# A change to a kernel

A Trainium2 kernel in Tile for eight cores. Each change is traced through the code before it is run; then its result is given, and at the end why.

## The inputs

From the reference program:

~~~python
kernel_name = 'mk_flamingo_gated_d1_seqx_r8_244991'
~~~

The reference program's inputs, by name, type and shape, before any split over the cores:

~~~text
x: bfloat16 [2, 512, 128]
ctx_768: bfloat16 [2, 154, 96]
g_xattn: bfloat16 [1]
g_ffn: bfloat16 [1]
L0_xattn_Wq: bfloat16 [128, 128]
L0_xattn_bq: bfloat16 [128]
L0_xattn_Wk: bfloat16 [96, 128]
L0_xattn_bk: bfloat16 [128]
L0_xattn_Wv: bfloat16 [96, 128]
L0_xattn_bv: bfloat16 [128]
L0_xattn_Wo: bfloat16 [128, 128]
L0_xattn_bo: bfloat16 [128]
L0_ffn_gate_w: bfloat16 [128, 8]
L0_ffn_w1: bfloat16 [8, 128, 512]
L0_ffn_b1: bfloat16 [8, 512]
L0_ffn_w2: bfloat16 [8, 512, 128]
L0_ffn_b2: bfloat16 [8, 128]
~~~

## The kernel

This version passes the check below.

~~~python
from concourse import mybir
BF = mybir.dt.bfloat16
F16 = mybir.dt.float16
F32 = mybir.dt.float32
AF = mybir.ActivationFunctionType
OP = mybir.AluOpType
AX = mybir.AxisListType
ET = mybir.EngineType
def input_shard_spec():
    return {
        "x": ("core_a", ("core_b", "hbm"), None),
        "ctx_768": ("core_a", None, None),
    }
def kernel(tc, ins, outs):
    nc = tc.nc
    out = outs[0]
    pe, dve, act, pool, sp = nc.tensor, nc.vector, nc.scalar, nc.gpsimd, nc.sync
    with tc.sbuf_pool(name="sb", bufs=1) as sb, tc.psum_pool(name="ps", bufs=1) as ps:
        def S(shape, dt, name):
            return sb.tile(shape, dt, name=name)
        def P(shape, dt, name, bank):
            return ps.tile(shape, dt, name=name, offset=bank * 2048)
        ident = S([128, 128], BF, "ident")
        onesb = S([128, 128], BF, "onesb")
        cmat = S([128, 128], BF, "cmat")
        x_s = S([128, 128], BF, "x_s")
        c_s = S([77, 192], BF, "c_s")
        wk = S([97, 128], BF, "wk")
        wv = S([97, 128], BF, "wv")
        wq = S([128, 128], BF, "wq")
        wo = S([128, 128], BF, "wo")
        bq = S([128, 128], BF, "bq")
        tie = S([128, 8], BF, "tie")
        bo = S([128, 1], BF, "bo")
        gw = S([128, 8], BF, "gw")
        g2 = S([128, 2], BF, "g2")
        w1 = S([128, 8, 512], BF, "w1")
        w2 = S([128, 8, 4, 128], BF, "w2")
        b1z = S([128, 512], BF, "b1z")
        b2z = S([128, 128], BF, "b2z")
        eps = S([128, 1], F32, "eps")
        cT = S([97, 256], BF, "cT")
        Vm = S([128, 4, 160], F16, "Vm")
        Vr = S([128, 4, 32], F16, "Vr")
        OM = S([128, 160], F16, "OM")
        OR = S([128, 32], F16, "OR")
        ohP = S([128, 4, 32], F16, "ohP")
        mask = S([128, 4], F32, "mask")
        mr = S([128, 4], F32, "mr")
        mrd = S([128, 32], F32, "mrd")
        mh = S([128, 16], F32, "mh")
        okm = S([128, 128], BF, "okm")
        okr = S([128, 1], F32, "okr")
        ok = S([128, 1], BF, "ok")
        fl = S([1, 1], mybir.dt.int32, "fl")
        acc = S([128, 128], BF, "mine")
        w1_d = ins["L0_ffn_w1"].rearrange("e d h -> d e h")
        w2_d = ins["L0_ffn_w2"].rearrange("e (p c) d -> p e (c d)", c=4)
        Km = [S([128, 128], F16, f"Km{j}") for j in range(4)]
        Pm12 = S([128, 4, 256], BF, "Pm12")
        Pm = [S([128, 4, 128], BF, f"Pm{j}")[:] for j in (0, 3, 4)]
        Pm[1:1] = [Pm12[:, :, 0:128], Pm12[:, :, 128:256]]
        sc = float(8 ** -0.5)
        M = S([128, 264], F16, "M")
        KR = S([128, 16, 32], F16, "KR")
        with tc.manual_schedule(engines={ET.PE, ET.Activation, ET.DVE, ET.Pool, ET.SP}):
            act.preload_act_table_set("natural_log_exp_and_others")
            dve.memset(onesb[:], 1.0)
            dve.memset(bq[:], 0.0)
            sp.dma_start(out=x_s[:], in_=ins["x"][0, :, :])
            sp.dma_start(out=wq[:], in_=ins["L0_xattn_Wq"][:, :])
            sp.dma_start(out=c_s[:], in_=ins["ctx_768"][0, :, :].rearrange("(p t) d -> p (t d)", t=2))
            sp.dma_start(out=wk[0:96, :], in_=ins["L0_xattn_Wk"][:, :])
            sp.dma_start(out=wk[96:97, :], in_=ins["L0_xattn_bk"][:].unsqueeze(0))
            sp.dma_start(out=g2[:, 0:1], in_=ins["g_xattn"][:].unsqueeze(0).to_broadcast([128, 1]))
            sp.dma_start(out=g2[:, 1:2], in_=ins["g_ffn"][:].unsqueeze(0).to_broadcast([128, 1]))
            sp.dma_start(out=wv[0:96, :], in_=ins["L0_xattn_Wv"][:, :])
            sp.dma_start(out=wo[:], in_=ins["L0_xattn_Wo"][:, :])
            pool.affine_select(ident[:], onesb[:], pattern=[[-1, 128]], compare_op=OP.is_equal, fill=0.0, base=0, channel_multiplier=1)
            pool.dma_start(out=bq[0:1, :], in_=ins["L0_xattn_bq"][:].unsqueeze(0))
            pool.dma_start(out=wv[96:97, :], in_=ins["L0_xattn_bv"][:].unsqueeze(0))
            pool.memset(b1z[:], -1e30)
            pool.dma_start(out=gw[:], in_=ins["L0_ffn_gate_w"][:, :])
            pool.dma_start(out=bo[:], in_=ins["L0_xattn_bo"][:].unsqueeze(1))
            for g in range(4):
                (sp, pool)[g % 2].dma_start(out=b1z[34 * g : 34 * g + 2, :], in_=ins["L0_ffn_b1"][2 * g : 2 * g + 2, :])
            pool.memset(OR[:], 0.0)
            for g in range(4):
                pool.memset(OR[32 * g : 32 * g + 26, 8 * g : 8 * g + 8], 1.0)
            for e in range(8):
                pool.memset(tie[:, e : e + 1], -e * 2.0**-31)
            pool.memset(b2z[:], 0.0)
            pool.memset(ohP[:], 0.0)
            for i in range(2):
                e = slice(4 * i, 4 * i + 4)
                sp.dma_start(out=w1[:, e, :], in_=w1_d[:, e, :])
                sp.dma_start(out=w2[:, e, :, :].rearrange("p e c d -> p e (c d)"), in_=w2_d[:, e, :])
            dve.memset(eps[:], 1e-5)
            dve.memset(cT[:], 0.0)
            dve.memset(cT[96:97, 0:128], 1.0)
            dve.memset(cT[96:97, 128:256].rearrange("p (g k) -> p g k", g=4)[:, :, 0:26], 1.0)
            dve.memset(Vm[:], 0.0)
            dve.memset(OM[:], 0.0)
            dve.memset(OM[:].rearrange("p (j f) -> p j f", f=40)[:, :, 0:8], 1.0)
            dve.tensor_reduce(mask[:], ident[:].rearrange("p (q j d) -> p j q d", q=4, j=4), AX.XY, OP.add)
            dve.tensor_reduce(mh[:], ident[:].rearrange("p (h d) -> p h d", h=16), AX.X, OP.add)
            dve.tensor_reduce(mr[:], ident[:].rearrange("p (r k) -> p r k", r=4), AX.X, OP.add)
            dve.tensor_copy(mrd[:].rearrange("p (r d) -> p r d", r=4), mr[:].unsqueeze(2).to_broadcast([128, 4, 8]))
            act.activation(cmat[:], ident[:], AF.Copy, bias=-1.0 / 128)
            act.activation(M[:, 0:128], ident[:], AF.Copy, bias=-1.0 / 128)
            act.activation(M[:, 136:264], ident[:], AF.Copy)
            def dummy(k, t):
                for _ in range(k):
                    pe.matmul(t, lhsT=onesb[:], rhs=onesb[:])
            def dummy_cols(k, t):
                for _ in range(k):
                    for q in range(4):
                        pe.matmul(t[32 * q : 32 * q + 32, :], lhsT=onesb[:, 0:32], rhs=onesb[:], skip_group_check=True)
            p_R = P([128, 4, 128], F32, "p_R", 4)
            p_d = p_R[:, 0, :]
            dummy(16, p_d)
            p_xT = P([128, 128], BF, "p_xT", 0)
            pe.transpose(p_xT[:], x_s[:], ident[:])
            st1 = S([128, 6], F32, "st1")
            ag1 = S([128, 2], F32, "ag1")
            dve.bn_stats(st1[:], x_s[:])
            dve.bn_aggr(ag1[:], st1[:])
            xT = S([128, 128], BF, "xT")
            act.activation(xT[:], p_xT[:], AF.Copy)
            p_cs = P([128, 128], F32, "p_cs", 3)
            dummy(2, p_d)
            pe.matmul(p_cs[:], lhsT=onesb[:], rhs=wq[:])
            ln1 = S([128, 1], F32, "ln1")
            rs1 = S([128, 1], F32, "rs1")
            act.activation(ln1[:], ag1[:, 1:2], AF.Ln, bias=eps[:])
            csm = S([128, 128], F32, "csm")
            dve.tensor_tensor(csm[:], p_cs[:], ag1[:, 0:1].to_broadcast([128, 128]), OP.mult)
            act.activation(rs1[:], ln1[:], AF.Exp, scale=-0.5)
            p_XW = P([128, 128], F32, "p_XW", 2)
            dummy(1, p_d)
            pe.matmul(p_XW[:], lhsT=xT[:], rhs=wq[:])
            p_cT = P([96, 160], BF, "p_cT", 1)
            pe.transpose(p_cT[:, 0:77], c_s[:, 0:96], ident[0:77, 0:77])
            pe.transpose(p_cT[:, 80:157], c_s[:, 96:192], ident[0:77, 0:77])
            XW = S([128, 128], F16, "XW")
            dve.tensor_tensor(XW[:], p_XW[:], csm[:], OP.subtract)
            dg1 = S([128, 128], F16, "dg1")
            dve.tensor_scalar(dg1[:], ident[:], rs1[:], None, OP.mult)
            dve.memset(KR[:, :, 26:32], 0.0)
            ga = S([128, 2], F32, "ga")
            gsn = S([128, 2], F32, "gsn")
            gt = S([128, 2], F32, "gt")
            ge = S([128, 2], F32, "ge")
            gd = S([128, 2], F32, "gd")
            gr = S([128, 2], F32, "gr")
            gn = S([128, 2], F32, "gn")
            cTv = p_cT[:].rearrange("p (t k) -> p t k", t=2)
            act.activation(cT[0:96, 0:128].rearrange("p (t k) -> p t k", t=2), cTv[:, :, 0:64], AF.Copy)
            act.activation(
                cT[0:96, 128:256].rearrange("p (g k) -> p g k", g=4)[:, :, 0:26].rearrange("p g (t k) -> p g t k", t=2),
                cTv[:, :, 64:77].unsqueeze(1).to_broadcast([96, 4, 2, 13]),
                AF.Copy,
            )
            p_Q = P([128, 128], F32, "p_Q", 5)
            p_K = P([128, 128], F32, "p_K", 7)
            p_V = P([128, 288], F32, "p_V", 6)
            dummy(5, p_d)
            pe.matmul(p_K[:], lhsT=wk[:], rhs=cT[:, 0:128], skip_group_check=True)
            pe.matmul(p_Q[:], lhsT=bq[:], rhs=onesb[:], start=True, stop=False)
            pe.matmul(p_Q[:], lhsT=XW[:], rhs=dg1[:], start=False, stop=True)
            pe.matmul(p_V[:, 256:288], lhsT=wk[:], rhs=cT[:, 128:160], skip_group_check=True)
            QT = S([128, 128], F16, "QT")
            act.activation(QT[:], p_Q[:], AF.Copy)
            def keys(j):
                dve.scalar_tensor_tensor(Km[j][:], p_K[:], 1.0, mask[:, j : j + 1].to_broadcast([128, 128]), OP.mult, OP.mult)
            keys(0)
            act.activation(ga[:], g2[:], AF.Abs)
            act.activation(ge[:], ga[:], AF.Exp, scale=-2.0)
            p_S = P([128, 4, 512], F32, "p_S", 0)
            def scores(*js):
                for j in js:
                    for q in range(4):
                        s = slice(32 * q, 32 * q + 32)
                        pe.matmul(p_S[:, q, 128 * j : 128 * j + 128], lhsT=Km[j][s, 0:128], rhs=QT[s, :])
            def exp(p, *js):
                out_p = Pm12[:] if js == (1, 2) else Pm[js[0]]
                act.activation(out_p, p, AF.Exp, scale=sc)
            def values(j, p_Z, p_O):
                if j < 4:
                    kw = dict(start=j == 0, stop=j == 3, skip_group_check=True)
                    for q in range(4):
                        s = slice(32 * q, 32 * q + 32)
                        pe.matmul(p_Z[s, :], lhsT=OM[:, 32 * j : 32 * j + 32], rhs=Pm[j][:, q, :], **kw)
                    for q in range(4):
                        s = slice(32 * q, 32 * q + 32)
                        pe.matmul(p_O[s, :], lhsT=Vm[:, q, 32 * j : 32 * j + 32], rhs=Pm[j][:, q, :], **kw)
                else:
                    kw = dict(start=False, stop=False, skip_group_check=True)
                    for c in range(4):
                        s = slice(32 * c, 32 * c + 32)
                        pe.matmul(p_Z[s, :], lhsT=OR[:], rhs=Pm[4][:, c, :], **kw)
                    for c in range(4):
                        s = slice(32 * c, 32 * c + 32)
                        pe.matmul(p_O[s, :], lhsT=Vr[:, c, :], rhs=Pm[4][:, c, :], **kw)
            woT = S([128, 128], BF, "woT")
            WoM = S([128, 264], F16, "WoM")
            bog = S([128, 128], F16, "bog")
            Mlo = S([128, 8], BF, "Mlo")
            WoMlo = S([128, 8], BF, "WoMlo")
            dummy(3, p_d)
            scores(0)
            exp(p_S[:, :, 0:128], 0)
            dve.scalar_tensor_tensor(
                KR[:, :, 0:26],
                p_V[:, 256:282].unsqueeze(1).to_broadcast([128, 16, 26]),
                1.0,
                mh[:].unsqueeze(2).to_broadcast([128, 16, 26]),
                OP.mult,
                OP.mult,
            )
            for c in range(4):
                pe.matmul(p_R[:, c, :], lhsT=KR[:, 4 * c : 4 * c + 4, :], rhs=QT[:])
            p_d2 = p_Q[:]
            pe.matmul(p_V[:, 0:128], lhsT=cT[:, 0:128], rhs=wv[:], skip_group_check=True)
            pe.matmul(p_V[:, 128:256], lhsT=cT[:, 128:256], rhs=wv[:], skip_group_check=True)
            exp(p_R[:], 4)
            for j in (1, 2, 3):
                keys(j)
            dve.tensor_copy(
                Vm[:].rearrange("p q (j f) -> p q j f", f=40)[:, :, :, 0:8],
                p_V[:, 0:128].rearrange("p (q j d) -> p q j d", q=4, j=4),
            )
            dve.scalar_tensor_tensor(
                Vr[:],
                p_V[:, 128:256].rearrange("p (c f) -> p c f", c=4),
                1.0,
                mrd[:].unsqueeze(1).to_broadcast([128, 4, 32]),
                OP.mult,
                OP.mult,
            )
            dummy(1, p_d2)
            pe.matmul(p_d2, lhsT=onesb[0:32, :], rhs=onesb[0:32, :])
            scores(1, 2, 3)
            exp(p_S[:, :, 128:384], 1, 2)
            exp(p_S[:, :, 384:512], 3)
            p_oT = P([128, 136], F32, "p_oT", 7)
            pe.matmul(p_oT[:, 0:128], lhsT=wo[:], rhs=ident[:], skip_group_check=True)
            pe.matmul(p_oT[:, 128:136], lhsT=cmat[:], rhs=gw[:], skip_group_check=True)
            dve.tensor_copy(woT[:], p_oT[:, 0:128])
            dve.tensor_scalar(M[:, 128:136], p_oT[:, 128:136], 0.5, None, OP.mult)
            dve.tensor_scalar(gsn[:], g2[:], 0.0, 2.0, OP.is_ge, OP.mult)
            dve.tensor_scalar(gd[:], ge[:], 1.0, None, OP.add)
            dve.scalar_tensor_tensor(Mlo[:], p_oT[:, 128:136], 0.5, M[:, 128:136], OP.mult, OP.subtract)
            dve.tensor_scalar(gn[:], ge[:], -1.0, 1.0, OP.mult, OP.add)
            dve.reciprocal(gr[:], gd[:])
            dve.scalar_tensor_tensor(gn[:], gsn[:], -1.0, gn[:], OP.add, OP.mult)
            dve.tensor_tensor(gt[:], gn[:], gr[:], OP.mult)
            pool.tensor_tensor(bog[:], bo[:].to_broadcast([128, 128]), gt[:, 0:1].to_broadcast([128, 128]), OP.mult)
            pool.dma_start(out=b2z[0:8, :], in_=ins["L0_ffn_b2"][:, :])
            p_Z = P([128, 128], F32, "p_Z", 6)
            p_O = P([128, 128], F32, "p_O", 5)
            p_dw = P([128, 128], F32, "p_dw", 4)[:]
            values(0, p_Z, p_O)
            values(4, p_Z, p_O)
            p_wm = P([128, 264], F32, "p_wm", 7)
            pe.matmul(p_wm[:], lhsT=woT[:], rhs=M[:], start=True, stop=False, skip_group_check=True)
            pe.matmul(p_wm[:, 128:136], lhsT=woT[:], rhs=Mlo[:], start=False, stop=True, skip_group_check=True)
            dummy(4, p_dw)
            dve.tensor_scalar(WoM[:], p_wm[:], gt[:, 0:1], None, OP.mult)
            dve.scalar_tensor_tensor(WoMlo[:], p_wm[:, 128:136], gt[:, 0:1], WoM[:, 128:136], OP.mult, OP.subtract)
            values(1, p_Z, p_O)
            values(2, p_Z, p_O)
            values(3, p_Z, p_O)
            kw = dict(start=False, stop=False, skip_group_check=True)
            def prefix(n):
                p_C = P([128, 128], F32, "p_C" + n, 7)
                p_X = P([128, 136], F32, "p_X" + n, 4)
                for t, c in ((p_C, slice(0, 128)), (p_X, slice(128, 264))):
                    pe.matmul(t[:], lhsT=xT[:], rhs=M[:, c], start=True, stop=False, skip_group_check=True)
                    pe.matmul(t[:], lhsT=bog[:], rhs=M[:, c], **kw)
                pe.matmul(p_X[:, 0:8], lhsT=xT[:], rhs=Mlo[:], **kw)
                pe.matmul(p_X[:, 0:8], lhsT=onesb[:], rhs=tie[:], **kw)
                pe.matmul(p_X[:, 0:8], lhsT=bog[:], rhs=Mlo[:], **kw)
                p_CT = P([128, 128], F32, "p_CT" + n, 0)
                pe.matmul(p_CT[:], lhsT=M[:, 0:128], rhs=xT[:], start=True, stop=False)
                pe.matmul(p_CT[:], lhsT=M[:, 0:128], rhs=bog[:], start=False, stop=False)
                return p_C, p_X, p_CT
            def rest(n, oT, p_C, p_X, p_CT):
                main = n == ""
                p_h = [P([128, 4, 128], F32, f"p_h{i}{n}", i) for i in range(1, 4)]
                pe.matmul(p_C[:], lhsT=oT[:], rhs=WoM[:, 0:128], start=False, stop=True, skip_group_check=True)
                pe.matmul(p_X[:], lhsT=oT[:], rhs=WoM[:, 128:264], **kw)
                pe.matmul(p_X[:, 0:8], lhsT=oT[:], rhs=WoMlo[:], start=False, stop=True, skip_group_check=True)
                pe.matmul(p_CT[:], lhsT=WoM[:, 0:128], rhs=oT[:], start=False, stop=True)
                if main:
                    dummy(9, p_h[2][:, 0, :])
                sq = S([128, 128], F32, f"sq{n}")
                ssq = S([128, 1], F32, f"ssq{n}")
                ln2 = S([128, 1], F32, f"ln2{n}")
                rs2 = S([128, 1], F32, f"rs2{n}")
                rs2h = S([128, 1], F16, f"rs2h{n}")
                dmA = [S([128, 128], BF, f"dmA{t}{n}") for t in range(2)]
                mx = S([128, 1], F32, f"mx{n}")
                mx2 = S([128, 2], F32, f"mx2{n}")
                mA = S([128, 2], F32, f"mA{n}")
                x1T = S([128, 128], F16, f"x1T{n}")
                ohT = S([128, 128], F16, f"ohT{n}")
                xnT = [S([128, 128], F16, f"xnT{t}{n}") for t in range(2)]
                act.activation(sq[:], p_C[:], AF.Square, accum_out=ssq[:])
                dve.tensor_reduce(mx[:], p_X[:, 0:8], AX.X, OP.max)
                dve.tensor_reduce(mx2[:], p_X[:, 0:8].rearrange("p (i t) -> p t i", t=2), AX.X, OP.max)
                dve.tensor_tensor(mA[:], mx2[:], mx[:].to_broadcast([128, 2]), OP.is_equal)
                dve.tensor_tensor(
                    ohP[:, :, 0:8],
                    p_X[:, 0:8].unsqueeze(1).to_broadcast([128, 4, 8]),
                    mx[:].unsqueeze(2).to_broadcast([128, 4, 8]),
                    OP.is_equal,
                )
                for t in range(2):
                    (dve, pool)[t].tensor_tensor(dmA[t][:], ident[:], mA[:, t : t + 1].to_broadcast([128, 128]), OP.mult)
                p_oh = P([128, 128], F32, f"p_oh{n}", 6)
                pe.matmul(p_oh[:], lhsT=ohP[:].rearrange("p g e -> p (g e)"), rhs=ident[:])
                dve.tensor_copy(ohT[:], p_oh[:])
                act.activation(ln2[:], ssq[:], AF.Ln, scale=1.0 / 128, bias=eps[:])
                act.activation(x1T[:], p_CT[:], AF.Copy)
                act.activation(rs2h[:], ln2[:], AF.Exp, scale=-0.5)
                p_h.insert(0, P([128, 4, 128], F32, f"p_h0{n}", 0))
                act.preload_act_table_set("gelu_and_others")
                p_n = [P([128, 128], F32, f"p_n{t}{n}", (5, 7)[t]) for t in range(2)]
                for t in range(2):
                    pe.matmul(p_n[t][:], lhsT=rs2h[:].to_broadcast([128, 128]), rhs=dmA[t][:])
                for t in range(2):
                    dve.tensor_tensor(xnT[t][:], p_n[t][:], x1T[:], OP.mult)
                b1v = b1z[:].rearrange("p (m c) -> p m c", c=4)
                for c in range(4):
                    for i in range(4):
                        s = slice(32 * i, 32 * i + 8)
                        pe.matmul(p_h[i][:, c, :], lhsT=b1v[s, :, c], rhs=ohT[s, :], start=c == 0, stop=False, skip_group_check=True)
                td = S([128, 8], F32, f"td{n}")
                tr = S([128, 8], F32, f"tr{n}")
                te = S([128, 8], F32, f"te{n}")
                ts = S([128, 1], F32, f"ts{n}")
                tw = S([128, 1], F32, f"tw{n}")
                sg = S([128, 1], F32, f"sg{n}")
                gAB = S([128, 2], F32, f"gAB{n}")
                x1r = S([128, 128], F32, f"x1r{n}")
                dve.tensor_copy(x1r[:], p_X[:, 8:136])
                hx = S([128, 1], F32, f"hx{n}")
                th = S([128, 8], F32, f"th{n}")
                dve.tensor_copy(rs2[:], rs2h[:])
                dve.scalar_tensor_tensor(hx[:], mx[:], -1.0, rs2[:], OP.mult, OP.mult)
                if main:
                    pool.tensor_scalar(okm[:], lnZ[:], 40.0, None, OP.is_le)
                    dve.scalar_tensor_tensor(okm[:], lnZ[:], -40.0, okm[:], OP.is_ge, OP.mult)
                    dve.tensor_reduce(okr[:], okm[:], AX.X, OP.min)
                    dve.tensor_copy(ok[:], okr[:])
                def router():
                    act.activation(th[:], p_X[:, 0:8], AF.Tanh, scale=rs2[:], bias=hx[:])
                    dve.tensor_scalar(td[:], th[:], -1.0, 1.0, OP.mult, OP.add)
                    dve.reciprocal(tr[:], td[:])
                    dve.scalar_tensor_tensor(te[:], th[:], 1.0, tr[:], OP.add, OP.mult)
                    dve.tensor_reduce(ts[:], te[:], AX.X, OP.add)
                    dve.reciprocal(tw[:], ts[:])
                    dve.tensor_tensor(sg[:], tw[:], gt[:, 1:2], OP.mult)
                    dve.tensor_scalar(gAB[:], mA[:], sg[:], None, OP.mult)
                p_B = P([128, 136], F32, f"p_B{n}", 7)
                base = S([128, 128], F32, f"base{n}")
                h = []
                for i in range(4):
                    for t in range(2):
                        w1v = w1[:, 2 * i + t, :].rearrange("p (m c) -> p m c", c=4)
                        for c in range(4):
                            pe.matmul(p_h[i][:, c, :], lhsT=w1v[:, :, c], rhs=xnT[t][:], start=False, stop=t == 1 and c == 3, skip_group_check=True)
                    hi = S([128, 4, 128], BF, f"h{i}{n}")
                    act.activation(hi[:], p_h[i][:], AF.Gelu)
                    h.append(hi)
                    if i == 0:
                        router()
                pe.matmul(p_B[:, 0:128], lhsT=ohT[:], rhs=b2z[:], skip_group_check=True)
                if main:
                    pe.matmul(p_B[:, 128:129], lhsT=onesb[:], rhs=ok[:], skip_group_check=True)
                dve.scalar_tensor_tensor(base[:], p_B[:, 0:128], sg[:], x1r[:], OP.mult, OP.add)
                if main:
                    dve.tensor_scalar(fl[:], p_B[0:1, 128:129], 127.5, None, OP.is_lt)
                p_Y = [P([128, 128], F32, f"p_Y{t}{n}", (5, 6)[t]) for t in range(2)]
                for i, t in ((0, 0), (0, 1), (1, 0), (1, 1), (2, 0), (3, 0), (2, 1), (3, 1)):
                    for c in range(4):
                        pe.matmul(p_Y[t][:], lhsT=h[i][:, c, :], rhs=w2[:, 2 * i + t, c, :], start=i == 0 and c == 0, stop=i == 3 and c == 3)
                accA = S([128, 128], F32, f"accA{n}")
                dve.scalar_tensor_tensor(accA[:], p_Y[0][:], gAB[:, 0:1], base[:], OP.mult, OP.add)
                if main:
                    dve.scalar_tensor_tensor(acc[:], p_Y[1][:], gAB[:, 1:2], accA[:], OP.mult, OP.add)
                else:
                    dve.scalar_tensor_tensor(accA[:], p_Y[1][:], gAB[:, 1:2], accA[:], OP.mult, OP.add)
                    pool.tensor_copy(acc[:], accA[:])
            lim = 10000.0 / sc
            def guarded():
                ma = S([128, 4], F32, "ma")
                mb = S([128, 4], F32, "mb")
                sK = S([128, 512], F32, "sK")
                rK = S([128, 128], F32, "rK")
                mq = S([128, 4, 32], BF, "mq")
                p_Z = P([128, 128], F32, "p_Zg", 6)
                p_O = P([128, 128], F32, "p_Og", 5)
                oT = S([128, 128], F16, "oTg")
                act.preload_act_table_set("natural_log_exp_and_others")
                Zl = S([128, 128], F32, "Zl")
                Zr = S([128, 128], F32, "Zr")
                for q in range(4):
                    s = slice(32 * q, 32 * q + 32)
                    p_a = P([128, 512], F32, f"p_a{q}", 1)
                    p_b = P([128, 512], F32, f"p_b{q}", 2)
                    p_c = P([128, 384], F32, f"p_c{q}", 3)
                    for j in range(4):
                        c = slice(128 * j, 128 * j + 128)
                        pe.matmul(p_a[:, c], lhsT=Km[j][s, :], rhs=QT[s, :], skip_group_check=True)
                        pe.matmul(p_b[:, c], lhsT=QT[s, :], rhs=Km[j][s, :], skip_group_check=True)
                    kr = KR[:, 4 * q : 4 * q + 4, :]
                    pe.matmul(p_c[:, 0:128], lhsT=QT[:], rhs=kr, skip_group_check=True)
                    pe.matmul(p_c[:, 128:256], lhsT=kr, rhs=QT[:], skip_group_check=True)
                    dve.tensor_reduce(ma[:], p_b[:].rearrange("p (j k) -> p j k", j=4), AX.X, OP.max)
                    dve.tensor_reduce(mb[:], p_c[:, 0:128].rearrange("p (j k) -> p j k", j=4)[:, :, 0:26], AX.X, OP.max)
                    dve.tensor_scalar(sK[:], p_a[:], lim, -lim, OP.min, OP.max)
                    dve.tensor_scalar(rK[:], p_c[:, 128:256], lim, -lim, OP.min, OP.max)
                    dve.tensor_tensor(ma[:], ma[:], mb[:], OP.max)
                    dve.tensor_scalar(mq[:], ma[:].unsqueeze(2).to_broadcast([128, 4, 32]), lim, -lim, OP.min, OP.max)
                    for j in range(4):
                        pe.matmul(p_b[:, 128 * j : 128 * j + 128], lhsT=mq[:, j, 0:1].to_broadcast([128, 128]), rhs=ident[:], skip_group_check=True)
                    pe.matmul(p_c[:, 256:384], lhsT=mq[:].rearrange("p j k -> p (j k)"), rhs=ident[:], skip_group_check=True)
                    for a, m in ((sK[:], p_b[:]), (rK[:], p_c[:, 256:384])):
                        dve.tensor_tensor(a, a, m, OP.subtract)
                        dve.tensor_scalar(a, a, 100.0, None, OP.min)
                    for j in range(4):
                        act.activation(Pm[j][:, q, :], sK[:, 128 * j : 128 * j + 128], AF.Exp, scale=sc)
                    act.activation(Pm[4][:, q, :], rK[:], AF.Exp, scale=sc)
                for j in (0, 4, 1, 2, 3):
                    values(j, p_Z, p_O)
                act.activation(Zl[:], p_Z[:], AF.Ln)
                act.activation(Zr[:], Zl[:], AF.Exp, scale=-1.0)
                dve.tensor_tensor(oT[:], p_O[:], Zr[:], OP.mult)
                rest("g", oT, *prefix("g"))
            p_C, p_X, p_CT = prefix("")
            p_d = P([128, 128], F32, "p_dd", 3)[:]
            lnZ = S([128, 128], F32, "lnZ")
            rZ = S([128, 128], F32, "rZ")
            oT = S([128, 128], F16, "oT")
            act.activation(lnZ[:], p_Z[:], AF.Ln)
            act.activation(rZ[:], lnZ[:], AF.Exp, scale=-1.0)
            dve.tensor_tensor(oT[:], p_O[:], rZ[:], OP.mult)
            rest("", oT, p_C, p_X, p_CT)
            flag = nc.values_load(fl[0:1, 0:1], engines=[ET.PE, ET.Activation, ET.DVE, ET.Pool], skip_runtime_bounds_check_because="only compared with zero")
            with tc.If(flag != 0, preferred_fallthrough_block=False):
                guarded()
        every = S([128, 1024], BF, "every")
        with tc.collective(replica_groups=[list(range(8))], shared_outs=[every[:]], sems=1) as cc:
            (recv,) = cc.sems
            cc.remote_dma_broadcast_einops(every[:], acc[:], remote_sem=recv, repeat="R (p f) d -> S (R p) (f d)", sizes={"f": 8})
            cc.wait_inc(recv, 16, acquire=[every[:]])
        nc.sync.dma_start(out=out[:, :, :].flatten().rearrange("(p f) -> p f", p=128), in_=every[:])
~~~

## The check

Each version is built for the chip and then run in the instruction-level simulator with its race detector on. The run must end, and the outputs must be finite and agree with the reference within bounds. A version can fail by a data race, a semaphore race, a deadlock, NaN or inf, wrong values, a read of memory that it has not written, or a refusal by the build. The simulator fills memory that was never written with NaN and refuses most reads of bytes that still belong to an earlier tile. Tile gives a tile its slot at its first write; tiles of one tag take their slots in the order in which the code first writes them, while other ready work may be reordered; a deadlock over slots is found when the kernel is built.

## Change 1, to the kernel above

~~~diff
--- before.py
+++ after.py
@@ -309,15 +309,18 @@
                 act.activation(sq[:], p_C[:], AF.Square, accum_out=ssq[:])
                 dve.tensor_reduce(mx[:], p_X[:, 0:8], AX.X, OP.max)
                 dve.tensor_reduce(mx2[:], p_X[:, 0:8].rearrange("p (i t) -> p t i", t=2), AX.X, OP.max)
-                dve.tensor_tensor(mA[:], mx2[:], mx[:].to_broadcast([128, 2]), OP.is_equal)
                 dve.tensor_tensor(
                     ohP[:, :, 0:8],
                     p_X[:, 0:8].unsqueeze(1).to_broadcast([128, 4, 8]),
                     mx[:].unsqueeze(2).to_broadcast([128, 4, 8]),
                     OP.is_equal,
                 )
+                dve.tensor_tensor(mA[:], mx2[:], mx[:].to_broadcast([128, 2]), OP.is_equal)
                 for t in range(2):
-                    (dve, pool)[t].tensor_tensor(dmA[t][:], ident[:], mA[:, t : t + 1].to_broadcast([128, 128]), OP.mult)
+                    if t == 0:
+                        dve.tensor_scalar(dmA[t][:], ident[:], mA[:, t : t + 1], None, OP.mult)
+                    else:
+                        pool.tensor_tensor(dmA[t][:], ident[:], mA[:, t : t + 1].to_broadcast([128, 128]), OP.mult)
                 p_oh = P([128, 128], F32, f"p_oh{n}", 6)
                 pe.matmul(p_oh[:], lhsT=ohP[:].rearrange("p g e -> p (g e)"), rhs=ident[:])
                 dve.tensor_copy(ohT[:], p_oh[:])
@@ -329,6 +332,8 @@
                 p_n = [P([128, 128], F32, f"p_n{t}{n}", (5, 7)[t]) for t in range(2)]
                 for t in range(2):
                     pe.matmul(p_n[t][:], lhsT=rs2h[:].to_broadcast([128, 128]), rhs=dmA[t][:])
+                if main:
+                    pe.matmul(p_h[3][:, 0, :], lhsT=onesb[0:32, :], rhs=onesb[0:32, :])
                 for t in range(2):
                     dve.tensor_tensor(xnT[t][:], p_n[t][:], x1T[:], OP.mult)
                 b1v = b1z[:].rearrange("p (m c) -> p m c", c=4)
~~~

### Trace

1. The hunks in order.
   - Hunk 1a: the `mA` `is_equal` moves below the `ohP` `is_equal`. It touches `mx`, `mx2`, `mA`, `ohP` and `p_X` (bank 4).
   - Hunk 1b: `dmA[0]` becomes `dve.tensor_scalar(dmA[t][:], ident[:], mA[:, t : t + 1], None, OP.mult)`. `dmA[1]` stays on `pool`.
   - Hunk 2: when `main`, a matmul with K=32 writes `p_h[3][:, 0, :]`, after the two `p_n` matmuls and before the bias matmuls.

2. Does the moved `mA` lose a writer or a reader? `mx` and `mx2` are written by the two `tensor_reduce` lines, still above. The first readers of `mA` are the two `dmA` products, below; `gAB` reads it much later. `ohP[:, :, 0:8]` needs only `p_X` and `mx`. Every name is written before it is read.

3. Is the new `tensor_scalar` legal? `ident` is BF [128,128] in SBUF, `mA[:, 0:1]` is an F32 [128,1] pointer scalar, and the output is BF [128,128] in SBUF. The Trainium skill's VectorE page lets a [P,1] scalar be read at its own dtype. Both inputs start at partition 0, so no quadrant mismatch arises. The values are 0 or 1 times identity, exact in BF.

4. `mA` is now written directly before its use as a pointer scalar, a distance at which same-engine reads can be stale on silicon. Does anything order them? Tile records the read after write through `mA` and emits the wait, since `tc.manual_schedule` fixes order while the operands remain tracked tiles. `sg` followed at once by `gAB` has the same shape. The Pool product depends on `mA` across engines and is tracked likewise. This part closes.

5. Which bank does `p_h[3]` name? Initially `p_h` holds `p_h1`, `p_h2`, `p_h3`. `p_h.insert(0, ...)` runs above the new line, so index 3 is `p_h3`, bank 3. `dummy(9, p_h[2][:, 0, :])` ran before the insertion and wrote the same `p_h3`. The tile already owns its slot. The write is [128,128] F32, 512 bytes per partition, inside the 2048-byte bank. `onesb[0:32, :]` was filled by the first memset.

6. Do the numbers survive? The new matmul leaves 32.0 in columns 0..127. The first bias matmul for i=3 has `start=c == 0`, so it clears the bank's bits and overwrites column block 0. For c=1, 2 and 3, `start` is False on clear bits, so they overwrite too. The `w1` matmuls then add. With writes in order, the 32.0 vanishes.

7. Are the writes ordered? The new operands start at partition 0 with K=32: row tile 0, bank 3. The bias loop at c=0 runs:
   - i=0: `s` = 0:8, row tile 0, bank 0
   - i=1: 32:40, row tile 1, bank 1
   - i=2: 64:72, row tile 2, bank 2
   - i=3: 96:104, row tile 3, bank 3

   For c=1 and c=3 the pairing is the same: tile i always goes to bank i. Only the new matmul breaks it, sending tile 0 into bank 3, at the very bytes that i=3, c=0 rewrites.

8. Could a wait fall between them? The bias matmuls read `ohT` and `b1z`. `ohT` is a DVE copy of `p_oh`, whose matmul stands before `p_n`, so that wait says nothing about the new matmul. `p_h[0]` reuses bank 0 after `x1T` reads `p_CT`, likewise earlier. The `xnT` multiplies read `p_n`, and PE waits for them only at `w1`. No cross-engine semaphore orders the pair.

9. Does the PE queue itself close it? The Trainium skill's PSUM page says different row tiles cannot access one PSUM bank at the same time and that software must synchronise them; a measured pair raised a collision. Tile gives two TensorE instructions queue order only, which it names insufficient across row tiles. Against this, the TensorE page reports matmuls completing in program order, and i=0 shares tile 0 with the new matmul, so it queues behind it. That narrows the overlap, yet completion order does not forbid simultaneous access. The suspicion stays open.

10. Does the older K=32 matmul show the same exposure? It writes `p_d2`, bank 5, and `scores(1, 2, 3)` then sends tile q to bank q, 0..3. No bank is shared. `dummy(9)` in bank 3 has K=128 and covers row tile 3 itself, so it occupies the rows that i=3 needs. In the new pair the rows 0..31 and 96..127 are disjoint.

11. Forecast: the DVE changes close, and ordered writes would leave correct values. The one fault found is the unsynchronised pair of row tiles 0 and 3 in bank 3, on the same bytes, which would be reported as a PSUM bank conflict. The intervening i=0 matmul and in-order completion leave a substantial chance that the check accepts it.

Verdict before the run: it fails with a data race (chance of passing: 45 in 100).

### Result

The version failed with a data race.

~~~text
concourse.bass_interp.WorkerRaceCondition: Worker process crashed during simulation: 1 (exit code 1), 2 (exit code 1), 3 (exit code 1), 4 (exit code 1), 5 (exit code 1), 6 (exit code 1), 7 (exit code 1), 8 (exit code 1)
Worker 1 raised bass_rust.PsumBankConflict: PSUM bank conflict (core 0): PE WRITE(p_h3_403) and the earlier PE WRITE(p_h3_403) both use PSUM bank 3, partitions 0-31, and nothing orders them: the earlier instruction is PE instruction #268 and engine PE is only synchronized with PE instructions through #262. PSUM collision: two Tensor Engine matmuls from different row tiles (stationary operands at SBUF partitions 0 and 96, tiling mode 32x128) write the same PSUM bank quadrant (partitions 0-127 and 0-127) without ordering. The PE array runs different row tiles of one tiling mode concurrently; on  [cut]
Prior Instruction I-450 :  PE Matmult out=[dt.float32@p_h3_403_set:[[512, 128], [1, 128]]] in=[dt.bfloat16@onesb_101_set:[[128, 32], [1, 128]], dt.bfloat16@onesb_101_set:[[128, 32], [1, 128]]] start_tensor_calc=True stop_tensor_calc=True tile_size=(32, 128) tile_position=(0, 0) ldweights=False  layer=timed_kernel
Current Instruction I-456 :  PE Matmult out=[dt.float32@p_h3_403_set:[[512, 128], [1, 128]]] in=[dt.float16@ohT_428_set+12288:[[128, 8], [1, 128]], dt.bfloat16@b1z_116_set+49152:[[512, 8], [4, 128]]] start_tensor_calc=True stop_tensor_calc=False tile_size=(32, 128) tile_position=(96, 0) ldweights=False  layer=timed_kernel
Prior Instruction Traceback:
File "kernel.py", line 455, in kernel
rest("", oT, p_C, p_X, p_CT)
File "kernel.py", line 336, in rest
pe.matmul(p_h[3][:, 0, :], lhsT=onesb[0:32, :], rhs=onesb[0:32, :])
~~~

## Trying a fix

Steps 7 and 9 found it: instruction I-450 is the added matmul at `tile_position=(0, 0)`, I-456 the i=3, c=0 bias matmul at (96, 0), both on `p_h3_403`, bank 3. PE instruction #268 lies beyond #262, so nothing orders them. A repair must give both one row tile.

~~~diff
--- before.py
+++ after.py
@@ -334,5 +334,5 @@
                     pe.matmul(p_n[t][:], lhsT=rs2h[:].to_broadcast([128, 128]), rhs=dmA[t][:])
                 if main:
-                    pe.matmul(p_h[3][:, 0, :], lhsT=onesb[0:32, :], rhs=onesb[0:32, :])
+                    pe.matmul(p_h[3][:, 0, :], lhsT=onesb[96:128, :], rhs=onesb[96:128, :])
                 for t in range(2):
                     dve.tensor_tensor(xnT[t][:], p_n[t][:], x1T[:], OP.mult)
~~~

Both writers of bank 3 now use row tile 3, where queue order suffices, and the i=3 bias matmul with `start=True` overwrites the 32.0. `onesb` is filled on all 128 partitions, so rows 96..127 are valid, and no tile, slot or space is added. The earlier `dummy(9, ...)` keeps its K=128 mode, already present before the change. The remaining risk is a fault in the reordered `mA` lines that the conflict hid. Chance of passing: 92 in 100.

The patched version passed the check.

The run confirms that the pair no longer conflicts; the patched version was not run on a chip. The patch cures the fault and adds no wait; it keeps the filler matmul, its K=32 and its bank, and moves only its operands. The `mA` and `dmA[0]` hunks passed with it but were not tested alone. "A repair must give both one row tile" is too strong: a wait between the two, or a separate bank, would also do.

## Why change 1 failed

The deciding rule is in the Trainium skill's PSUM page: different row tiles may not access one PSUM bank at the same time, and software must order them. The bias matmuls send tile i to bank i, before the change and after it; the added matmul sent tile 0 into bank 3.

A chip may be exposed too: that page measured such writes into one bank and quadrant raising error 1004 at four or more fp32 columns per matmul. This pair was not run on a chip.

The trace in hindsight. The forecast was right. Steps 7 and 9 decided it. The result settles the doubt left open in step 9: the i=0 matmul between the two and in-order completion do not order them for the detector. Step 8's finding that no semaphore orders the pair agrees with the message. Step 11's substantial chance of acceptance rested on that doubt. Step 10's contrast holds against the code: the older K=32 matmul writes `p_d2`, which `scores` does not use. The patched version passed, which agrees with steps 4 and 6 on the DVE lines and the overwritten 32.0.

To carry over. When a matmul that uses only some of the array's rows (here K=32) is added or moved, compare its row tile (start partition of the stationary operand) with that of each unsynchronized matmul writing the same PSUM bank and quadrant; PE queue order does not protect different row tiles of one tiling mode.
